# Skipping unused expert tiles at run time on all engines, and a separate semaphore for the first weight load

A Trainium2 kernel in raw Bass, reviewed for correctness before it was run.

## The reference

~~~python
import numpy as np
import jax
import jax.numpy as jnp
def _softmax(x, axis=-1):
    return jax.nn.softmax(x, axis=axis)
def _gelu(x):
    return jax.nn.gelu(x, approximate=True)
def _silu(x):
    return jax.nn.silu(x)
def _sigmoid(x):
    return jax.nn.sigmoid(x)
def _layernorm(x, axis=-1, eps=1e-05):
    m = jnp.mean(x, axis=axis, keepdims=True)
    v = jnp.var(x, axis=axis, keepdims=True)
    return (x - m) / jnp.sqrt(v + eps)
def _scatter_add(tgt, idx, src, axis=0):
    return tgt.at[idx].add(src)
def _segment_sum(src, seg, n):
    return jax.ops.segment_sum(src, seg, n)
kernel_name = 'mk_decoder_postln_d1_seqx_r2_d5625b'
def setup_inputs(seed: int=0):
    np.random.seed(seed)
    _w = jnp.asarray
    def _rec_inputs():
        import jax
        import jax.numpy as jnp
        _rk = jax.random.key(seed)
        x = 7.22e-05 + 1 * jax.random.normal(jax.random.fold_in(_rk, 1), (2, 1024, 512), jnp.float32)
        _lenS = 1024 - jax.random.randint(jax.random.fold_in(_rk, 7), (2,), 0, max(1, 1024 // 4) + 1, jnp.int32)
        _lenS2 = 2048 - jax.random.randint(jax.random.fold_in(_rk, 8), (2,), 0, max(1, 2048 // 4) + 1, jnp.int32)
        _ctx_1024P = jax.random.normal(jax.random.fold_in(_rk, 11), (2, 16, 512), jnp.float32)
        _ctx_1024c = jax.random.dirichlet(jax.random.fold_in(_rk, 511), 0.3 * jnp.ones((16,), jnp.float32), (2, 2048))
        _ctx_1024t = jnp.einsum('bsk,bkd->bsd', _ctx_1024c, _ctx_1024P)
        _ctx_1024t = _ctx_1024t * jax.lax.rsqrt(jnp.mean(jnp.square(_ctx_1024t)) + 1e-12) * 0.953939
        ctx_1024 = 4.13588e-05 + 0.999923 * (_ctx_1024t + 0.3 * jax.random.normal(jax.random.fold_in(_rk, 611), (2, 2048, 512), jnp.float32))
        _validS = jnp.arange(1024)[None, :] < _lenS[:, None]
        _validS2 = jnp.arange(2048)[None, :] < _lenS2[:, None]
        _causal = jnp.tril(jnp.ones((1024, 1024), dtype=bool))
        mask_Bx1xSxS2_ik1 = jnp.where(jnp.broadcast_to(_validS2[:, None, None, :], (2, 1, 1024, 2048)), 1, 0).astype(jnp.int32)
        return (x, ctx_1024, mask_Bx1xSxS2_ik1)
    x, ctx_1024, mask_Bx1xSxS2_ik1 = _rec_inputs()
    def _L0_attn_setup():
        import jax, jax.numpy as jnp
        import numpy as np
        D_MODEL = 512
        QHEADS = 16
        KVHEADS = 4
        G = QHEADS // KVHEADS
        D_Q = D_MODEL // QHEADS
        D_KV = D_MODEL // QHEADS * KVHEADS
        BATCH, SEQ = (2, 1024)
        def _xavier(key, shape):
            fan_out, fan_in = shape
            lim = (6.0 / (fan_in + fan_out)) ** 0.5
            return jax.random.uniform(key, shape, jnp.float32, -lim, lim)
        key = jax.random.key(seed)
        ks = jax.random.split(key, 5)
        x = jax.random.normal(ks[0], (BATCH, SEQ, D_MODEL), jnp.float32)
        wq = _xavier(ks[1], (D_MODEL, D_MODEL))
        bq = jnp.zeros((D_MODEL,), jnp.float32)
        wk = _xavier(ks[2], (D_KV, D_MODEL))
        bk = jnp.zeros((D_KV,), jnp.float32)
        wv = _xavier(ks[3], (D_KV, D_MODEL))
        bv = jnp.zeros((D_KV,), jnp.float32)
        wo = _xavier(ks[4], (D_MODEL, D_MODEL))
        bo = jnp.zeros((D_MODEL,), jnp.float32)
        return {'x': x, 'wq': wq, 'bq': bq, 'wk': wk, 'bk': bk, 'wv': wv, 'bv': bv, 'wo': wo, 'bo': bo}
    _L0_attn_all = _L0_attn_setup()
    _L0_attn_in = {k: v for k, v in _L0_attn_all.items() if k in ('wq', 'bq', 'wk', 'bk', 'wv', 'bv', 'wo', 'bo')}
    del _L0_attn_all
    def _L0_xattn_setup():
        import jax, jax.numpy as jnp
        import numpy as np
        EMB, HEADS = (512, 16)
        B, S = (4, 1024)
        key = jax.random.key(seed)
        ks = jax.random.split(key, 12)
        scale = 1.0 / np.sqrt(EMB)
        inp = {'q': jax.random.normal(ks[0], (B, S, EMB), jnp.float32), 'k': jax.random.normal(ks[1], (B, S, EMB), jnp.float32), 'v': jax.random.normal(ks[2], (B, S, EMB), jnp.float32), 'mask': jax.random.randint(ks[3], (B, 1, S, S), 0, 2, jnp.int32), 'Wq': jax.random.normal(ks[4], (EMB, EMB), jnp.float32) * scale, 'bq': jnp.zeros((EMB,), jnp.float32), 'Wk': jax.random.normal(ks[5], (EMB, EMB), jnp.float32) * scale, 'bk': jnp.zeros((EMB,), jnp.float32), 'Wv': jax.random.normal(ks[6], (EMB, EMB), jnp.float32) * scale, 'bv': jnp.zeros((EMB,), jnp.float32), 'Wo': jax.random.normal(ks[7], (EMB, EMB), jnp.float32) * scale, 'bo': jnp.zeros((EMB,), jnp.float32)}
        return inp
    _L0_xattn_all = _L0_xattn_setup()
    _L0_xattn_in = {k: v for k, v in _L0_xattn_all.items() if k in ('Wq', 'bq', 'Wk', 'bk', 'Wv', 'bv', 'Wo', 'bo')}
    del _L0_xattn_all
    def _L0_ffn_setup():
        import jax, jax.numpy as jnp
        import numpy as np
        B, S, H, E = (4, 1024, 512, 8)
        key = jax.random.key(seed)
        k1, k2, k3 = jax.random.split(key, 3)
        scale_w = 1.0 / np.sqrt(H)
        return {'x': jax.random.normal(k1, (B, S, H), dtype=jnp.float32), 'router_w': jax.random.normal(k2, (H, E), dtype=jnp.float32) * scale_w, 'router_b': jnp.zeros((E,), dtype=jnp.float32), 'expert_w': jax.random.normal(k3, (E, H, H), dtype=jnp.float32) * scale_w, 'expert_b': jnp.zeros((E, H), dtype=jnp.float32)}
    _L0_ffn_all = _L0_ffn_setup()
    _L0_ffn_in = {k: v for k, v in _L0_ffn_all.items() if k in ('router_w', 'router_b', 'expert_w', 'expert_b')}
    del _L0_ffn_all
    return {'x': x, 'ctx_1024': ctx_1024, 'mask_Bx1xSxS2_ik1': mask_Bx1xSxS2_ik1, 'L0_attn_wq': _L0_attn_in['wq'], 'L0_attn_bq': _L0_attn_in['bq'], 'L0_attn_wk': _L0_attn_in['wk'], 'L0_attn_bk': _L0_attn_in['bk'], 'L0_attn_wv': _L0_attn_in['wv'], 'L0_attn_bv': _L0_attn_in['bv'], 'L0_attn_wo': _L0_attn_in['wo'], 'L0_attn_bo': _L0_attn_in['bo'], 'L0_xattn_Wq': _L0_xattn_in['Wq'], 'L0_xattn_bq': _L0_xattn_in['bq'], 'L0_xattn_Wk': _L0_xattn_in['Wk'], 'L0_xattn_bk': _L0_xattn_in['bk'], 'L0_xattn_Wv': _L0_xattn_in['Wv'], 'L0_xattn_bv': _L0_xattn_in['bv'], 'L0_xattn_Wo': _L0_xattn_in['Wo'], 'L0_xattn_bo': _L0_xattn_in['bo'], 'L0_ffn_router_w': _L0_ffn_in['router_w'], 'L0_ffn_router_b': _L0_ffn_in['router_b'], 'L0_ffn_expert_w': _L0_ffn_in['expert_w'], 'L0_ffn_expert_b': _L0_ffn_in['expert_b']}
def reference(x, ctx_1024, mask_Bx1xSxS2_ik1, L0_attn_wq, L0_attn_bq, L0_attn_wk, L0_attn_bk, L0_attn_wv, L0_attn_bv, L0_attn_wo, L0_attn_bo, L0_xattn_Wq, L0_xattn_bq, L0_xattn_Wk, L0_xattn_bk, L0_xattn_Wv, L0_xattn_bv, L0_xattn_Wo, L0_xattn_bo, L0_ffn_router_w, L0_ffn_router_b, L0_ffn_expert_w, L0_ffn_expert_b):
    import jax
    import jax.numpy as jnp
    def _L0_attn_ref(x, wq, bq, wk, bk, wv, bv, wo, bo):
        import jax, jax.numpy as jnp
        import numpy as np
        D_MODEL = 512
        QHEADS = 16
        KVHEADS = 4
        G = QHEADS // KVHEADS
        D_Q = D_MODEL // QHEADS
        D_KV = D_MODEL // QHEADS * KVHEADS
        BATCH, SEQ = (2, 1024)
        def _xavier(key, shape):
            fan_out, fan_in = shape
            lim = (6.0 / (fan_in + fan_out)) ** 0.5
            return jax.random.uniform(key, shape, jnp.float32, -lim, lim)
        b, n, _ = x.shape
        scaling = D_Q ** (-0.5)
        q = (x @ wq.T + bq).reshape(b, n, QHEADS, D_Q).transpose(0, 2, 1, 3)
        k = (x @ wk.T + bk).reshape(b, n, KVHEADS, D_Q).transpose(0, 2, 1, 3)
        v = (x @ wv.T + bv).reshape(b, n, KVHEADS, D_Q).transpose(0, 2, 1, 3)
        q = q.reshape(b, KVHEADS, G, n, D_Q).transpose(0, 2, 1, 3, 4)
        attn = jnp.einsum('bghnd,bhsd->bghns', q, k) * scaling
        attn = jax.nn.softmax(attn, axis=-1)
        out = jnp.einsum('bghns,bhsd->bghnd', attn, v)
        out = out.transpose(0, 3, 2, 1, 4).reshape(b, n, D_MODEL)
        return out @ wo.T + bo
    def _L0_xattn_ref(q, k, v, mask, Wq, bq, Wk, bk, Wv, bv, Wo, bo):
        import jax, jax.numpy as jnp
        import numpy as np
        EMB, HEADS = (512, 16)
        B, S = (4, 1024)
        Bq, Sq, E = q.shape
        H = HEADS
        D = E // H
        Q = (q @ Wq.T + bq).reshape(Bq, Sq, H, D).transpose(0, 2, 1, 3)
        K = (k @ Wk.T + bk).reshape(Bq, -1, H, D).transpose(0, 2, 1, 3)
        V = (v @ Wv.T + bv).reshape(Bq, -1, H, D).transpose(0, 2, 1, 3)
        scores = jnp.einsum('bhqd,bhkd->bhqk', Q, K) / jnp.sqrt(jnp.float32(D))
        scores = jnp.where(mask == 1, jnp.float32(-1000000000.0), scores)
        attn = jax.nn.softmax(scores, axis=-1)
        out = jnp.einsum('bhqk,bhkd->bhqd', attn, V)
        out = out.transpose(0, 2, 1, 3).reshape(Bq, Sq, E)
        return out @ Wo.T + bo
    def _L0_ffn_ref(x, router_w, router_b, expert_w, expert_b):
        import jax, jax.numpy as jnp
        import numpy as np
        B, S, H, E = (4, 1024, 512, 8)
        b, s, h = x.shape
        xt = x.reshape(b * s, h)
        logits = xt @ router_w + router_b
        probs = jax.nn.softmax(logits, axis=-1)
        gate = jnp.max(probs, axis=-1)
        idx = jnp.argmax(probs, axis=-1)
        out_all = jnp.einsum('th,ehd->ted', xt, expert_w) + expert_b[None, :, :]
        e_out = jnp.take_along_axis(out_all, idx[:, None, None], axis=1)[:, 0, :]
        y = gate[:, None] * e_out
        return y.reshape(b, s, h)
    x = _layernorm(x + _L0_attn_ref(x, L0_attn_wq, L0_attn_bq, L0_attn_wk, L0_attn_bk, L0_attn_wv, L0_attn_bv, L0_attn_wo, L0_attn_bo), axis=-1)
    x = _layernorm(x + _L0_xattn_ref(x, ctx_1024, ctx_1024, mask_Bx1xSxS2_ik1, L0_xattn_Wq, L0_xattn_bq, L0_xattn_Wk, L0_xattn_bk, L0_xattn_Wv, L0_xattn_bv, L0_xattn_Wo, L0_xattn_bo), axis=-1)
    x = _layernorm(x + _L0_ffn_ref(x, L0_ffn_router_w, L0_ffn_router_b, L0_ffn_expert_w, L0_ffn_expert_b), axis=-1)
    return x
_drawn_inputs = setup_inputs
def setup_inputs(seed=0):
    import zlib
    import numpy as np
    out = dict(_drawn_inputs(seed))
    spreads = {'L0_attn_bq': (0.0, 0.1),
     'L0_attn_bk': (0.0, 0.1),
     'L0_attn_bv': (0.0, 0.1),
     'L0_attn_bo': (0.0, 0.1),
     'L0_xattn_bq': (0.0, 0.1),
     'L0_xattn_bk': (0.0, 0.1),
     'L0_xattn_bv': (0.0, 0.1),
     'L0_xattn_bo': (0.0, 0.1),
     'L0_ffn_router_b': (0.0, 0.1),
     'L0_ffn_expert_b': (0.0, 0.1)}
    factors = {}
    for name, (base, spread) in spreads.items():
        noise = np.random.default_rng([zlib.crc32(name.encode()), seed]).standard_normal(out[name].shape)
        drawn = base * np.exp(spread * noise) if base else spread * noise
        out[name] = jnp.asarray(drawn.astype(out[name].dtype))
    for name, factor in factors.items():
        out[name] = (out[name] * factor).astype(out[name].dtype)
    return out
~~~

## The kernel before

This version passed the check below.

Parts that the change does not touch are left out, as marked.

~~~python
from contextlib import ExitStack
import concourse.bass as bass
from concourse import mybir
F32 = mybir.dt.float32
F32R = mybir.dt.float32r
BF16 = mybir.dt.bfloat16
I32 = mybir.dt.int32
U32 = mybir.dt.uint32
ALU = mybir.AluOpType
ACT = mybir.ActivationFunctionType
AX = mybir.AxisListType
RMAX = bass.bass_isa.ReduceOp.max
ds = bass.ds
P = 128
B, S, D = 2, 1024, 512
SK = 2048
T = B * S
H, HKV, DH = 16, 4, 32
KC = D // P
GK = 256
NG = SK // GK
E = 8
XT = T // P + E - 1
R = 3 * DH
ROW = D + 4
XB, YB = 6, 4
EPS = 1e-5
SCALE = float(DH) ** -0.5
MASKED = -float(2 ** 100)
QT = S // P
NT = T // P
NB = 4
KV_ST = (4 * 3 + 2) * 16
STK = 3 * 16
BANK_S = 0
BANK_O = 4
BANK_A = 5
BANK_T = 7
BANK_L = 7
OUT_BANKS = ((2, 2), (4, 3))
BANK_Q = 4
def decoder_layer(nc, x, xT, ctxT, mask, wqT, bq, wkT, bk, wvT, bv, woT, bo,
                  xwqT, xbq, xwkT, xbk, xwvT, xbv, xwoT, xbo, rw, rb, ew, eb, out):
    with ExitStack() as ctx:
        def sb(name, shape, dt=F32):
            return ctx.enter_context(nc.sbuf_tensor(name, shape, dt))
        def sem(name):
            return ctx.enter_context(nc.semaphore(name))
        def dram(name, shape, dt=F32):
            return nc.dram_tensor(name, shape, dt, kind="Internal").ap()
        ps = ctx.enter_context(nc.psum_tensor("ps", [P, 8, 512], F32))
# ... lines 52 to 63 left out
        W = [xw[:, n * KC * D:(n + 1) * KC * D].rearrange("p (k n) -> p k n", k=KC) for n in range(5)]
# ... lines 65 to 126 left out
        chosen = sb("chosen", [P, NT, E])
        scan = sb("scan", [P, 2, 2 * NT + 1, E])
        before = scan[:, 0, NT:, :]
        many = sb("many", [P, E, NT])
        tiles = sb("tiles", [P, E])
        scan_e = sb("scan_e", [P, 2, 2 * E + 1])
        first = scan_e[:, 1, E:]
        slotf = sb("slotf", [P, NT])
        slot_u = sb("slot_u", [P, NT], U32)
        tile_e = sb("tile_e", [1, XT, E])
        tile_f = sb("tile_f", [1, XT])
        tile_i = sb("tile_i", [1, XT], I32)
        number = sb("number", [P, NT], I32)
        steps = sb("steps", [P, NT])
        iotaT = sb("iotaT", [1, XT])
        earlier = sb("earlier", [P, P])
        ones = sb("ones", [P, P])
        zeros = sb("zeros", [P, ROW])
        eps_s = sb("eps_s", [P, 1])
        names = """consts w_self xt0 xt1 xt2 xt3 bias w_out w_xq w_kv w_xo
            pj_mm pj_hi pj_done pj_st0 pj_st1 pv_st0 pv_st1
            mask_in0 mask_in1 mask_eq mask_red mask_st grp_ok grp_all flag tbl_ok
            s_stk0 s_stk1 s_stk2 s_stk3 s_score s_exp s_pv s_acc s_amm s_amax s_afin s_at s_arow s_mrow s_out s_free
            c_stk0 c_stk1 c_stk2 c_stk3 c_score c_exp c_pv c_acc c_amm c_amax c_afin c_at c_arow c_mrow c_out c_free c_mask
            r_den0 r_den1 r_rec r_out o_num0 o_num1 o_ready o_x0 o_x1 o_xb o_mm o_add o_st o_var o_sd o_rs o_y o_yst0 o_yst1 o_tr o_xt
            passed f_w f_lm f_lc f_lg f_l f_ex f_sel f_cum f_slot f_te f_ebz f_ebi f_ebs f_ebd f_zero f_sc f_xs0 f_xs1 f_xs2 f_xs3 f_xs4 f_xs5 f_tr f_xc f_mm
            f_os0 f_os1 f_os2 f_os3 f_acc f_st f_var f_sd f_rs f_n""".split()
        s = {n: sem(n) for n in names}
        kv = [{n: sem(f"{n}_kv{i}") for n in "ctx mm hi done st".split()} for i in range(4)]
        rest = [{n: sem(f"{n}_rest{b}") for n in "load free amm amax top score exp pv".split()} for b in range(B)]
        block = ctx.enter_context(nc.Block())
        JOBS = [(t, kind) for t in range(T // 512) for kind in ("k", "v", 0, 1, 2, 3)]
        HEADJOBS = [j for j, (_, kind) in enumerate(JOBS) if kind != "v"]
        QJOBS = 4 * (T // 512)
        def query_jobs(t):
            return range(max(2 * t - 8, 0), 2 * t - 6 if t < 9 else QJOBS) if t >= 4 else ()
        PJ_BANKS = BANK_A
        FIRST_MAX = 16
        FIRST_ROW = 21
        @block.sync
        def _(sp):
            sp.dma_start(W[1][:, :, 0:P], wkT.rearrange("(k p) n -> p k n", p=P)).then_inc(s["w_self"], 16)
            sp.dma_start(xt[:, :, 0:512], xT[:, 0:512].rearrange("(k p) t -> p k t", p=P)).then_inc(s["xt0"], 16)
            sp.dma_start(W[1][:, :, P:2 * P], wvT.rearrange("(k p) n -> p k n", p=P)).then_inc(s["w_self"], 16)
            sp.dma_start(W[0][:, :, :], wqT.rearrange("(k p) n -> p k n", p=P)).then_inc(s["w_self"], 16)
            for dst, src in ((bq_s, bq), (bk_s, bk)):
                sp.dma_start(dst[:, :], src).then_inc(s["bias"], 16)
            sp.dma_start(bv_s[:, :], bv.broadcast_to([P, P])).then_inc(s["bias"], 16)
            for t in range(1, 4):
                sp.dma_start(xt[:, :, t * 512:(t + 1) * 512],
                             xT[:, t * 512:(t + 1) * 512].rearrange("(k p) t -> p k t", p=P)).then_inc(s[f"xt{t}"], 16)
            def store_parts(dst, head, cols, high, low, keys, done):
                rows = dst[ds(head * R, 4 * R), cols].rearrange("(h c d) t -> c h d t", c=3, d=DH)
                for c, src in enumerate((high, low, high) if keys else (high, high, low)):
                    sp.dma_start(rows[c], src.bitcast(F32)).then_inc(done, 16)
            def load_head(pre, buf, qrow, krow, vrow, q, k, v, nk):
                sp.dma_start(qst[0:R, buf, :].bitcast(F32), q[ds(qrow, R), :]).then_inc(s[f"{pre}_stk{buf}"], 16)
                sp.dma_start(kst[0:R, buf, 0:nk].bitcast(F32), k[ds(krow, R), :]).then_inc(s[f"{pre}_stk{buf}"], 16)
                sp.dma_start(vst[:, buf, 0:nk // P, 0:DH], v[ds(vrow, P), 0:(nk // P) * DH]
                             .rearrange("p (c d) -> p c d", d=DH)).then_inc(s[f"{pre}_stk{buf}"], 16)
# ... lines 187 to 191 left out
            for j, (t, kind) in enumerate(JOBS):
# ... lines 193 to 205 left out
                if j == len(JOBS) // B - 1:
                    for n in range(2):
                        sp.wait_ge(s[f"pj_st{n}"], 48 * hj // 2)
                        sp.wait_ge(s[f"pv_st{n}"], 64 * vj // 2)
                    sp.wait_ge(s["consts"], 17)
                    for g in range(3):
                        load_head("s", g, g * R, 0, 0, q_sc, k_sc, v_sc, S)
                if j == FIRST_ROW + 1:
                    row_of_maxima("s", 0, 0)
            for dst, src in ((xbq_s, xbq), (xbk_s, xbk), (eb_in, eb)):
                sp.dma_start(dst[:, :], src).then_inc(s["bias"], 16)
            for dst, src in ((xbv_s, xbv), (bo_s[0], bo), (bo_s[1], xbo), (rb_s, rb)):
                sp.dma_start(dst[:, :], src.broadcast_to([P, src.shape[1]])).then_inc(s["bias"], 16)
            sp.dma_start(rw_s[:, :, :], rw.rearrange("(k p) e -> p k e", p=P)).then_inc(s["bias"], 16)
            for n in range(2):
                sp.wait_ge(s[f"pj_st{n}"], 48 * hj // 2)
                sp.wait_ge(s[f"pv_st{n}"], 64 * vj // 2)
            def self_load(u4, g):
                load_head("s", g, u4 * (4 * R) + g * R, u4 * R, u4 * P, q_sc, k_sc, v_sc, S)
            def self_units(j, last=False):
                for g in range(4):
                    if not (last and g > 0):
# ... lines 228 to 336 left out
            def rest_loads(b, n, h):
                r = rest[b]
                with sp.If(dense[b]):
                    with sp.Fori(1, NG) as slot:
                        sp.wait_ge(r["free"], n + slot)
                        sp.sem_inc(s["passed"], 1)
                        sp.dma_start(kx[0:R, :].bitcast(F32), xk_sc[ds(slot * H * R + (b * NG * H * R + h * R), R), :]).then_inc(r["load"], 16)
                        sp.dma_start(vx[:, :, 0:DH], xv_sc[ds(slot * H * P + (b * NG * H * P + h * P), P), :]
                                     .rearrange("p (c d) -> p c d", d=DH)).then_inc(r["load"], 16)
# ... lines 346 to 350 left out
            for b in range(B):
# ... lines 352 to 358 left out
                if b == 0:
# ... lines 360 to 363 left out
                    load_expert(3)
                def cross_units(j, last=False):
                    for g in range(4):
                        n = 14 + 14 * (4 * j + g)
# ... lines 368 to 388 left out
            sp.wait_ge(s["o_mm"], 2 * NT)
            for e in (0, 1, 4):
                load_expert(e)
            sp.wait_ge(s["o_add"], 2 * NT)
            load_expert(2)
            sp.wait_ge(s["f_ebz"], 4)
            for part in range(2):
                sp.dma_start(eb_s[part * DH:part * DH + 1, :].bitcast(F32),
                             eb_sc[part * E:(part + 1) * E, :].rearrange("(o e) n -> o (e n)", o=1)).then_inc(s["f_ebi"], 16)
            sp.wait_ge(s["f_lm"], 4)
            for e in range(5, E):
                load_expert(e)
            for n in range(XT):
                if n == 0:
                    sp.wait_ge(s["f_sc"], 16 * NT)
                if n >= XB:
                    sp.wait_ge(s[f"f_os{(n - XB) % YB}"], 16 * ((n - XB) // YB + 1))
                sp.dma_start(xs[n % XB], xs_sc[n * P:(n + 1) * P, :]).then_inc(s[f"f_xs{n % XB}"], 16)
            for n in range(YB):
                sp.wait_ge(s[f"f_os{n}"], 16 * ((XT + YB - 1 - n) // YB))
        @block.gpsimd
        def _(pool):
            nc.gpsimd.memset(ident[:, :], 0.0).then_inc(s["consts"], 1)
            nc.gpsimd.memset(neg_ident[:, :], 0.0).then_inc(s["consts"], 1)
            nc.gpsimd.memset(vst[:, :, :, :], 1.0).then_inc(s["consts"], 1)
            nc.gpsimd.memset(vx[:, :, :], 1.0).then_inc(s["consts"], 1)
            pool.wait_ge(s["consts"], 4)
            nc.gpsimd.memset(kst[96:97, :, :].bitcast(F32), -1.0).then_inc(s["consts"], 1)
            pool.wait_ge(s["consts"], 5)
            nc.gpsimd.memset(kx[96:97, :].bitcast(F32), -1.0).then_inc(s["consts"], 1)
            pool.wait_ge(s["consts"], 6)
            nc.gpsimd.memset(eps_s[:, :], EPS).then_inc(s["consts"], 1)
            pool.wait_ge(s["consts"], 7)
            nc.gpsimd.affine_select(out=ident[:, :], in_=ident[:, :], compare_op=ALU.not_equal, fill=1.0, base=0,
                                    pattern=[[-1, P]], channel_multiplier=1).then_inc(s["consts"], 1)
            nc.gpsimd.affine_select(out=neg_ident[:, :], in_=neg_ident[:, :], compare_op=ALU.not_equal, fill=MASKED, base=0,
                                    pattern=[[-1, P]], channel_multiplier=1).then_inc(s["consts"], 1)
            nc.gpsimd.iota(iota8[:, :], pattern=[[1, E]], base=0, channel_multiplier=0,
                           allow_small_or_imprecise_dtypes=True).then_inc(s["consts"], 1)
            nc.gpsimd.iota(steps[:, :], pattern=[[P, NT]], base=0, channel_multiplier=0,
                           allow_small_or_imprecise_dtypes=True).then_inc(s["consts"], 1)
            nc.gpsimd.iota(iotaT[:, :], pattern=[[1, XT]], base=0, channel_multiplier=0,
                           allow_small_or_imprecise_dtypes=True).then_inc(s["consts"], 1)
            nc.gpsimd.memset(ones[:, :], 1.0).then_inc(s["consts"], 1)
            nc.gpsimd.memset(zeros[:, :], 0.0).then_inc(s["consts"], 1)
            nc.gpsimd.iota(number[:, :], pattern=[[P, NT]], base=0, channel_multiplier=1).then_inc(s["consts"], 1)
            pool.wait_ge(s["consts"], 15)
            nc.gpsimd.iota(zeros[:, D + 1:D + 2].bitcast(I32), pattern=[[0, 1]], base=T, channel_multiplier=0).then_inc(s["consts"], 1)
            nc.gpsimd.affine_select(out=earlier[:, :], in_=ones[:, :], compare_op=ALU.is_gt, fill=0.0, base=0,
                                    pattern=[[1, P]], channel_multiplier=-1).then_inc(s["consts"], 1)
            for pre in "sc":
                pool.sem_inc(s[f"{pre}_free"], 2)
            def store_unit(pre, a, u, par):
                pool.wait_ge(s[f"{pre}_acc"], u + 2)
                pool.sem_inc(s["passed"], 1)
                pool.dma_start(att_sc[a][ds(u * P, P), :], o_stage[:, par, :]).then_inc(s[f"{pre}_out"], 16)
                pool.wait_ge(s[f"{pre}_out"], u * 16 + 16)
                pool.sem_inc(s[f"{pre}_free"], 1)
            def mask_load(i, par):
                pool.dma_start(mask_i[:, par, :], mask[ds(i * P, P), :]).then_inc(s[f"mask_in{par}"], 16)
            def mask_pair(j, last=False):
                for par in range(2):
                    i = 2 * j + par
# ... lines 452 to 455 left out
                    pool.sem_inc(s["passed"], 1)
                    nc.gpsimd.tensor_scalar(mask_b[:, par, :], mask_i[:, par, :], 1.0, None, ALU.is_equal).then_inc(s["mask_eq"], 1)
                    pool.wait_ge(s["mask_eq"], i + 1)
                    pool.sem_inc(s["passed"], 1)
                    pool.dma_start(mask_sc[ds(i * P, P), :], mask_b[:, par, :]).then_inc(s["mask_st"], 16)
                    pool.wait_ge(s["mask_st"], i * 16 + 16)
                    pool.sem_inc(s["passed"], 1)
                    store_unit("s", 0, i, par)
            pool.wait_ge(s["xt3"], 16)
            mask_load(0, 0)
            with pool.Fori(0, 7) as j:
# ... lines 467 to 471 left out
            pool.dma_start(xs_sc.rearrange("(n p) d -> p n d", p=P),
                           zeros[:, :].rearrange("p (o d) -> p o d", o=1).broadcast_to([P, XT, ROW])).then_inc(s["f_zero"], 16)
            with pool.Fori(8, 16) as j:
                for par in range(2):
                    store_unit("s", 0, 2 * j + par, par)
            def residuals(a):
                for t in range(8):
                    pool.wait_ge(s[f"o_x{t % 2}"], 64 * a + 16 * (t // 2) + 16)
                    for i in range(2):
                        nc.gpsimd.tensor_tensor(xres[a][t % 2][:, i, :], xres[a][t % 2][:, i, :], bo_s[a][:, :], ALU.add).then_inc(s["o_xb"], 1)
            pool.wait_ge(s["bias"], 16 * 11)
            residuals(0)
            with pool.Fori(0, 16) as j:
# ... lines 485 to 488 left out
            pool.sem_inc(s["passed"], 1)
            nc.gpsimd.memset(eb_s.bitcast(F32), 0.0).then_inc(s["f_ebz"], 1)
            nc.gpsimd.memset(two_ones[:, :].bitcast(F32), 0.0).then_inc(s["f_ebz"], 1)
            pool.wait_ge(s["f_ebz"], 2)
            nc.gpsimd.memset(two_ones[0:1, :].bitcast(F32), 1.0).then_inc(s["f_ebz"], 1)
            pool.wait_ge(s["f_ebz"], 3)
            nc.gpsimd.memset(two_ones[DH:DH + 1, :].bitcast(F32), 1.0).then_inc(s["f_ebz"], 1)
            pool.wait_ge(s["f_zero"], 16)
            pool.wait_ge(s["f_slot"], 1)
            for i in range(NT):
                nc.gpsimd.indirect_dma_start(xs_sc, bass.IndirectOffsetOnAxis(ap=slot_u[:, i:i + 1], axis=0), y[:, i, :], None)\
                  .then_inc(s["f_sc"], 16)
            for n in range(XT):
                pool.wait_ge(s["f_n"], n + 1)
                nc.gpsimd.indirect_dma_start(out, bass.IndirectOffsetOnAxis(ap=xs[n % XB][:, D + 1:D + 2].bitcast(U32), axis=0), ys[n % YB],
                                             None, bounds_check=T - 1, oob_is_err=False).then_inc(s[f"f_os{n % YB}"], 16)
        @block.scalar
        def _(act):
            for pre in "sc":
                act.sem_inc(s[f"{pre}_exp"], 2)
                act.sem_inc(s[f"{pre}_acc"], 1)
                act.sem_inc(s[f"{pre}_arow"], 1)
                act.sem_inc(s[f"{pre}_mrow"], 16)
            def copy_maxima(pre, n):
                act.wait_ge(s[f"{pre}_at"], n + 3)
                act.wait_ge(s[f"{pre}_mrow"], 16 * n + 16)
                nc.scalar.activation(m_row[:, :], ps[0:QT, BANK_T, 0:P], ACT.Copy).then_inc(s[f"{pre}_arow"], 1)
            act.wait_ge(s["bias"], 16 * 3)
            for n, j in enumerate(HEADJOBS):
                t, kind = JOBS[j]
# ... lines 519 to 521 left out
                bias = bk_s[:, 0:1] if kind == "k" else bq_s[:, kind:kind + 1]
                nc.scalar.activation(hi[:, n % 2, :], ps[:, j % PJ_BANKS, :], ACT.Identity, bias=bias).then_inc(s["pj_hi"], 1)
                if j == FIRST_ROW:
                    copy_maxima("s", 0)
# ... lines 526 to 531 left out
            def unit_result(pre, u, chunks, par):
                act.wait_ge(s[f"{pre}_pv"], chunks * u + chunks + 2)
                act.wait_ge(s[f"{pre}_free"], u + 1)
                nc.scalar.activation(o_stage[:, par, :], ps[:, BANK_O, :], ACT.Copy).then_inc(s[f"{pre}_acc"], 1)
            def self_units(j, last=False):
                for g in range(4):
                    u = 4 * j + g
# ... lines 539 to 543 left out
            def context_slot(k, n):
                for m in range(4):
                    act.wait_ge(k["mm"], 6 * n + m + 1)
                    act.wait_ge(k["st"], KV_ST * n + KV_ST)
                    nc.scalar.activation(hi4[:, m, :], ps[:, m, 0:GK], ACT.Identity, bias=xbk_s[:, m:m + 1]).then_inc(k["hi"], 1)
            with act.Fori(0, 6) as j:
                self_units(j)
            act.wait_ge(s["bias"], 16 * 11)
            for n in range(2):
                act.wait_ge(s[f"pj_st{n}"], 48 * 10)
            context_slot(kv[2], 0)
            act.wait_ge(kv[2]["st"], 2 * KV_ST)
            context_slot(kv[3], 0)
            self_units(6)
            self_units(7, last=True)
            def norm_stage(a):
# ... lines 560 to 566 left out
                def query_parts(t):
                    for j in query_jobs(t) if a == 0 else ():
                        act.wait_ge(s["pj_mm"], len(JOBS) + j + 1)
                        if j == 0:
                            act.wait_ge(kv[3]["st"], 2 * KV_ST)
                        if j >= 2:
                            act.wait_ge(s[f"pj_st{j % 2}"], 48 * (10 + j // 2))
                        nc.scalar.activation(hi[:, j % 2, :], ps[:, BANK_Q + j % 4, :], ACT.Identity, bias=xbq_s[:, j % 4:j % 4 + 1])\
                          .then_inc(s["pj_hi"], 1)
                def logits(q):
                    act.wait_ge(s["f_lm"], q + 1)
                    nc.scalar.activation(lgT[:, q * 512:(q + 1) * 512], ps[0:E, BANK_L, :], ACT.Copy).then_inc(s["f_lc"], 1)
                for t in range(8):
                    act.wait_ge(s["o_var"], 16 * a + 2 * t + 2)
                    nc.scalar.activation(sd[:, t % 2 * 2:t % 2 * 2 + 2, 0], mv[:, t % 2 * 2:t % 2 * 2 + 2, 1], ACT.Sqrt,
                                         bias=eps_s[:, 0:1]).then_inc(s["o_sd"], 1)
                    if t:
                        turned(t - 1)
# ... lines 585 to 596 left out
            for b in range(B):
                with act.If(dense[b]):
                    with act.Fori(0, NG - 1) as n:
                        context_slot(kv[b], n)
                    act.wait_ge(kv[b]["st"], NG * KV_ST)
                    act.sem_inc(s["passed"], 1)
            nc.scalar.activation(hi[0:E, 0, :], eb_in[:, :], ACT.Copy).then_inc(s["f_ebs"], 1)
            for b in range(B):
                for n in range(2):
                    copy_maxima("c", 16 * b + n)
                def cross_units(j, last=False):
                    for g in range(4):
                        u = 4 * j + g
# ... lines 610 to 620 left out
                                                         ps[:, BANK_S:BANK_S + 2, :], ACT.Exp, scale=SCALE).then_inc(r["exp"], 1)
                            act.wait_ge(r["pv"], 14 * u + 15)
                            act.sem_inc(s["passed"], 1)
                        if not (last and g >= 2):
                            copy_maxima("c", n + 2)
                        unit_result("c", n, 2, g % 2)
                with act.Fori(0, 3) as j:
                    cross_units(j)
                cross_units(3, last=True)
            norm_stage(1)
            act.wait_ge(s["f_l"], 3)
            nc.scalar.activation(ex[:, :, :], lg[:, :, :], ACT.Exp).then_inc(s["f_ex"], 1)
            def root(n):
                act.wait_ge(s["f_var"], n + 1)
                nc.scalar.activation(sd[:, n % 4, 0:1], mv[:, n % 4, 1:2], ACT.Sqrt, bias=eps_s[:, 0:1]).then_inc(s["f_sd"], 1)
            for n in range(XT):
                act.wait_ge(s["f_tr"], n + 1)
                if n >= 2:
                    act.wait_ge(s["f_mm"], n - 1)
                nc.scalar.activation(xsT[:, n % 2, :, :], ps[:, 4 + n % 2, :].rearrange("p (k t) -> p k t", k=KC), ACT.Copy)\
                  .then_inc(s["f_xc"], 1)
                if n >= 3:
                    root(n - 3)
            for n in range(XT - 3, XT):
                root(n)
        @block.tensor
        def _(pe):
            for pre in "sc":
                pe.sem_inc(s[f"{pre}_pv"], 2)
                pe.sem_inc(s[f"{pre}_at"], 2)
            for r in rest:
                pe.sem_inc(r["free"], 1)
                pe.sem_inc(r["pv"], 1)
            mm = nc.tensor.matmul
            def scores(bank, st_buf, q_buf, c, masked=None):
                for half in range(2):
                    cols = slice(half * 512, half * 512 + 512)
# ... lines 658 to 663 left out
                return last
            def weighted(v_buf, par, first, stop):
                for half in range(2):
                    last = mm(ps[64 * half:64 * half + 64, BANK_O, :], v_buf, probs[:, par, half * 512:half * 512 + 512],
# ... lines 668 to 670 left out
                pe.wait_ge(s[f"{pre}_afin"], n + 2)
                pe.wait_ge(s[f"{pre}_arow"], n + 1)
                nc.tensor.transpose(ps[0:QT, BANK_T, 0:P], m_fin[:, par, :], ident[:, :]).then_inc(s[f"{pre}_at"], 1)
            def self_max(n, buf, i):
                for half in range(2):
                    pe.wait_ge(s["s_amax"], 16 * n + 2 * i + half + 1)
                    mm(ps[:, BANK_A + half, :], qst[0:96, buf, i * P:(i + 1) * P],
                       kst[0:96, buf, half * 512:half * 512 + 512], start=True, stop=True).then_inc(s["s_amm"], 1)
            for j, (t, kind) in enumerate(JOBS):
                if j >= PJ_BANKS:
                    pe.wait_ge(s["pj_done"], j - PJ_BANKS + 1)
                if j == 0:
                    pe.wait_ge(s["w_self"], 48)
                if kind == "k":
                    pe.wait_ge(s[f"xt{t}"], 16)
                if j == FIRST_MAX:
                    pe.wait_ge(s["consts"], 17)
                    for n in range(2):
                        pe.wait_ge(s[f"s_stk{n}"], STK)
                if j == FIRST_ROW:
                    transpose_maxima("s", 0, 0)
                bank = j % PJ_BANKS
                for half in range(2):
                    if kind == "v":
                        for i in range(2 * half, 2 * half + 2):
# ... lines 696 to 707 left out
            pe.wait_ge(s["pj_done"], len(JOBS))
            def self_units(j, last=False):
                for g in range(4):
                    u = 4 * j + g
# ... lines 712 to 714 left out
                    for c in range(QT + 1):
# ... lines 716 to 725 left out
                        if ahead and c < QT:
                            if c == 0:
                                pe.wait_ge(s[f"s_stk{buf2}"], STK * (j + (g + 2) // 4) + STK)
                            self_max(u + 2, buf2, c)
            def context_slot(k_, n, buf, bank_free=None):
                pe.wait_ge(k_["ctx"], 16 * n + 16)
                for m in range(4):
                    if bank_free is not None:
                        pe.wait_ge(bank_free, m + 2)
                    for k in range(KC):
                        last = mm(ps[:, m, 0:GK], W[0][:, k, m * P:(m + 1) * P], cx[buf][:, k, :], start=(k == 0), stop=(k == KC - 1))
                    last.then_inc(k_["mm"], 1)
                for c in range(2):
                    if bank_free is not None:
                        pe.wait_ge(bank_free, c + 6)
                    for k in range(KC):
                        last = mm(ps[:, BANK_A + c, :], cx[buf][:, k, c * P:(c + 1) * P], W[1][:, k, :], start=(k == 0), stop=(k == KC - 1))
                    last.then_inc(k_["mm"], 1)
            with pe.Fori(0, 6) as j:
                self_units(j)
            pe.wait_ge(s["w_kv"], 32)
            pe.wait_ge(s["s_amax"], 16 * 26 + 2)
            context_slot(kv[2], 0, 0)
# ... lines 749 to 840 left out
            for b in range(B):
# ... lines 842 to 846 left out
                for n in range(2):
                    transpose_maxima("c", 16 * b + n, n)
                def cross_units(j, last=False):
                    for g in range(4):
                        u = 4 * j + g
# ... lines 852 to 867 left out
                        pe.wait_ge(s["c_exp"], 2 * n + 3)
                        weighted(vst[:, g, 0, :], 0, True, True).then_inc(s["c_pv"], 1)
                        r = rest[b]
                        taken = before + 7 if ahead else before
                        with pe.If(dense[b]):
                            with pe.Fori(0, NG - 1) as sl:
                                pe.wait_ge(r["load"], sl * 48 + taken * 48 + 48)
                                for c in range(2):
                                    scores(BANK_S, kx, g, c, masked=mx).then_inc(r["score"], 1)
                                    pe.wait_ge(r["exp"], 14 * u + sl * 2 + c + 1)
                                    weighted(vx[:, c, :], 0, False, True).then_inc(r["pv"], 1)
                                pe.wait_ge(r["pv"], 14 * u + sl * 2 + 3)
                                pe.sem_inc(r["free"], 1)
                        pe.wait_ge(s["c_exp"], 2 * n + 4)
                        weighted(vst[:, g, 1, :], 1, False, True).then_inc(s["c_pv"], 1)
                        if ahead:
                            transpose_maxima("c", n + 2, g % 2)
# ... lines 885 to 890 left out
                last = nc.tensor.transpose(ps[:, BANK_L, i * E:(i + 1) * E], lgT[:, i * P:(i + 1) * P], ident[0:E, 0:E])
            last.then_inc(s["f_lg"], 1)
            pe.wait_ge(s["f_sel"], 1)
            mm(ps[:, 2, 0:NT * E], earlier[:, :], chosen[:, :, :].rearrange("p i e -> p (i e)"), start=True, stop=True).then_inc(s["f_cum"], 1)
            mm(ps[:, 3, 0:NT * E], ones[:, :], chosen[:, :, :].rearrange("p i e -> p (i e)"), start=True, stop=True).then_inc(s["f_cum"], 1)
            def turn(n):
                pe.wait_ge(s[f"f_xs{n % XB}"], 16 * (n // XB) + 16)
                if n >= 2:
                    pe.wait_ge(s["f_xc"], n - 1)
                for k in range(KC):
                    last = nc.tensor.transpose(ps[:, 4 + n % 2, k * P:(k + 1) * P], xs[n % XB][:, k * P:(k + 1) * P], ident[:, :])
                last.then_inc(s["f_tr"], 1)
            turn(0)
            turn(1)
            pe.wait_ge(s["f_te"], 1)
            pe.wait_ge(s["f_ebi"], 32)
            pe.wait_ge(s["f_w"], 16 * E)
            for n in range(XT):
                expert = pe.value_load(tile_i[0:1, n:n + 1], min_val=0, max_val=E - 1)
                pe.wait_ge(s["f_xc"], n + 1)
                if n >= 4:
                    pe.wait_ge(s["f_acc"], n - 3)
                for k in range(KC):
                    mm(ps[:, n % 4, :], xsT[:, n % 2, k, :], xw[:, ds(expert * (KC * D) + k * D, D)], start=(k == 0), stop=True,
                       skip_group_check=True)
                last = mm(ps[:, n % 4, :], two_ones[:, :], eb_s[:, ds(expert * D, D)], start=False, stop=True, skip_group_check=True)
                last.then_inc(s["f_mm"], 1)
                if n + 2 < XT:
                    turn(n + 2)
        @block.vector
        def _(dve):
            for pre in "sc":
                dve.sem_inc(s[f"{pre}_amax"], 2)
                dve.sem_inc(s[f"{pre}_afin"], 1)
            for k in kv:
                dve.sem_inc(k["done"], 1)
                dve.sem_inc(k["st"], KV_ST)
            for r in rest:
                dve.sem_inc(r["amax"], 1)
            dve.sem_inc(s["mask_red"], 2)
            dve.wait_ge(s["bias"], 16 * 3)
            def invert_sums(a, b):
                dve.wait_ge(s[f"r_den{b}"], 16 * a + 16)
                nc.vector.reciprocal(den_s[:, b, :], den_s[:, b, :]).then_inc(s["r_rec"], 1)
            def final_max(pre, n, par, src):
                dve.wait_ge(s[f"{pre}_at"], n + 1)
# ... lines 937 to 954 left out
            for j, (t, kind) in enumerate(JOBS):
                first_max(j, 0)
                if kind == "v":
# ... lines 958 to 960 left out
                    nc.vector.tensor_tensor(v_stage[:, v % 2, :].rearrange("p (i n) -> p i n", i=4),
                                            ps[:, j % PJ_BANKS, :].rearrange("p (i n) -> p i n", i=4),
                                            bv_s[:, :].rearrange("p (o n) -> p o n", o=1).broadcast_to([P, 4, P]),
                                            ALU.add).then_inc(s["pj_done"], 1)
                    v += 1
                else:
# ... lines 967 to 1146 left out
            dve.wait_ge(s["f_l"], 2)
            nc.vector.tensor_tensor(lg[:, :, :], lg[:, :, :], per_token(top[:, :]), ALU.subtract).then_inc(s["f_l"], 1)
            dve.wait_ge(s["f_ex"], 1)
            for i in range(NT):
# ... lines 1151 to 1170 left out
            flag(nc.vector.reduce_sum(scan_e[:, 0, E + 1:], many[:, :, :], AX.X))
            for n, d in enumerate((1, 2, 4)):
                flag(nc.vector.tensor_tensor(scan_e[:, (n + 1) % 2, E:], scan_e[:, n % 2, E:], scan_e[:, n % 2, E - d:2 * E + 1 - d], ALU.add))
            flag(nc.vector.tensor_scalar(tiles[:, :], first[:, 0:E], float(P), None, ALU.mult))
            flag(nc.vector.tensor_tensor(lg[:, :, :], ps[:, 2, 0:NT * E].rearrange("p (i e) -> p i e", i=NT), before[:, 0:NT, :], ALU.add))
            flag(nc.vector.tensor_tensor(lg[:, :, :], lg[:, :, :], per_expert(tiles[:, :]), ALU.add))
            flag(nc.vector.tensor_tensor(lg[:, :, :], lg[:, :, :], chosen[:, :, :], ALU.mult))
            flag(nc.vector.reduce_sum(slotf[:, :], lg[:, :, :], AX.X))
            nc.vector.tensor_copy(slot_u[:, :], slotf[:, :]).then_inc(s["f_slot"], 1)
            flag(nc.vector.tensor_tensor(tile_e[:, :, :], iotaT[:, :].rearrange("p (n o) -> p n o", o=1).broadcast_to([1, XT, E]),
                                         first[0:1, 0:E].rearrange("p (o e) -> p o e", o=1).broadcast_to([1, XT, E]), ALU.is_ge))
            flag(nc.vector.reduce_sum(tile_f[:, :], tile_e[:, :, :], AX.X))
            nc.vector.tensor_scalar(tile_i[:, :], tile_f[:, :], -1.0, None, ALU.add).then_inc(s["f_te"], 1)
            for n in range(XT + 1):
                if n < XT:
                    dve.wait_ge(s["f_mm"], n + 1)
                    if n >= YB:
                        dve.wait_ge(s[f"f_os{n % YB}"], 16 * (n // YB))
                    nc.vector.scalar_tensor_tensor(out=ys[n % YB], in0=ps[:, n % 4, :], scalar=xs[n % XB][:, D:D + 1],
                                                   in1=xs[n % XB][:, 0:D], op0=ALU.mult, op1=ALU.add).then_inc(s["f_acc"], 1)
                if n >= 1:
                    m = n - 1
                    dve.wait_ge(s["f_sd"], m + 1)
                    nc.vector.reciprocal(sd[:, m % 4, 1:2], sd[:, m % 4, 0:1]).then_inc(s["f_rs"], 1)
                    dve.wait_ge(s["f_rs"], m + 1)
                    nc.vector.tensor_scalar(ys[m % YB], ys[m % YB], mv[:, m % 4, 0:1], sd[:, m % 4, 1:2],
                                            ALU.subtract, ALU.mult).then_inc(s["f_n"], 1)
                if n < XT:
                    dve.wait_ge(s["f_acc"], n + 1)
                    nc.vector.bn_stats(st[:, n % 4, :], ys[n % YB]).then_inc(s["f_st"], 1)
                    dve.wait_ge(s["f_st"], n + 1)
                    if n >= 4:
                        dve.wait_ge(s["f_n"], n - 3)
                    nc.vector.bn_aggr(mv[:, n % 4, :], st[:, n % 4, :]).then_inc(s["f_var"], 1)
def kernel(**inputs):
    import numpy as _np
    import concourse.bacc as _bacc
    from concourse import mybir as _mybir
    from concourse.bass_utils import run_bass_kernel_spmd as _run
    a = {k: _np.asarray(v) for k, v in inputs.items()}
    def column(v, n):
        return v.reshape(n, -1).T
    def turned(m):
        return m.reshape(-1, m.shape[-1]).T
    laid = {
        "x": a["x"].reshape(T, D), "xT": turned(a["x"]), "ctxT": turned(a["ctx_1024"]),
# ... lines 1217 to 1226 left out
    for name, v in laid.items():
        v = _np.ascontiguousarray(v)
        arrays[f"{name}_dram"] = v
        args.append(nc.dram_tensor(f"{name}_dram", v.shape, _mybir.dt.from_np(v.dtype), kind="ExternalInput").ap())
    args.append(nc.dram_tensor("out_dram", (T, D), F32, kind="ExternalOutput").ap())
# ... lines 1232 to 1235 left out
~~~

## The change

The expert stage reserves 23 token tiles, enough for the worst split of 2048 tokens over 8 experts, yet a given routing usually fills fewer. A new row `tile_u` marks the tiles that hold tokens. Every engine loads the marks of tiles 16 to 22 into registers and wraps its work on those tiles in a run-time `If`, so empty tiles cost no load, transpose, matmul, norm or store. The key-projection weights also get their own semaphore `w_k`, so the first job can start before the value and query weights have landed.

~~~diff
--- before.py
+++ after.py
@@ -1,5 +1,5 @@
-from contextlib import ExitStack
+from contextlib import ExitStack, nullcontext
 import concourse.bass as bass
 from concourse import mybir
 F32 = mybir.dt.float32
 F32R = mybir.dt.float32r
@@ -135,16 +135,17 @@
         slot_u = sb("slot_u", [P, NT], U32)
         tile_e = sb("tile_e", [1, XT, E])
         tile_f = sb("tile_f", [1, XT])
         tile_i = sb("tile_i", [1, XT], I32)
+        tile_u = sb("tile_u", [1, XT], I32)
         number = sb("number", [P, NT], I32)
         steps = sb("steps", [P, NT])
         iotaT = sb("iotaT", [1, XT])
         earlier = sb("earlier", [P, P])
         ones = sb("ones", [P, P])
         zeros = sb("zeros", [P, ROW])
         eps_s = sb("eps_s", [P, 1])
-        names = """consts w_self xt0 xt1 xt2 xt3 bias w_out w_xq w_kv w_xo
+        names = """consts w_k w_self xt0 xt1 xt2 xt3 bias w_out w_xq w_kv w_xo
             pj_mm pj_hi pj_done pj_st0 pj_st1 pv_st0 pv_st1
             mask_in0 mask_in1 mask_eq mask_red mask_st grp_ok grp_all flag tbl_ok
             s_stk0 s_stk1 s_stk2 s_stk3 s_score s_exp s_pv s_acc s_amm s_amax s_afin s_at s_arow s_mrow s_out s_free
             c_stk0 c_stk1 c_stk2 c_stk3 c_score c_exp c_pv c_acc c_amm c_amax c_afin c_at c_arow c_mrow c_out c_free c_mask
@@ -162,11 +163,16 @@
             return range(max(2 * t - 8, 0), 2 * t - 6 if t < 9 else QJOBS) if t >= 4 else ()
         PJ_BANKS = BANK_A
         FIRST_MAX = 16
         FIRST_ROW = 21
+        def used_tiles(eng):
+            eng.wait_ge(s["f_te"], 1)
+            return [None] * NT + [eng.value_load(tile_u[0:1, n:n + 1], min_val=0, max_val=1) for n in range(NT, XT)]
+        def where_used(eng, used, n):
+            return eng.If(used[n]) if n >= NT else nullcontext()
         @block.sync
         def _(sp):
-            sp.dma_start(W[1][:, :, 0:P], wkT.rearrange("(k p) n -> p k n", p=P)).then_inc(s["w_self"], 16)
+            sp.dma_start(W[1][:, :, 0:P], wkT.rearrange("(k p) n -> p k n", p=P)).then_inc(s["w_k"], 16)
             sp.dma_start(xt[:, :, 0:512], xT[:, 0:512].rearrange("(k p) t -> p k t", p=P)).then_inc(s["xt0"], 16)
             sp.dma_start(W[1][:, :, P:2 * P], wvT.rearrange("(k p) n -> p k n", p=P)).then_inc(s["w_self"], 16)
             sp.dma_start(W[0][:, :, :], wqT.rearrange("(k p) n -> p k n", p=P)).then_inc(s["w_self"], 16)
             for dst, src in ((bq_s, bq), (bk_s, bk)):
@@ -397,16 +403,19 @@
                              eb_sc[part * E:(part + 1) * E, :].rearrange("(o e) n -> o (e n)", o=1)).then_inc(s["f_ebi"], 16)
             sp.wait_ge(s["f_lm"], 4)
             for e in range(5, E):
                 load_expert(e)
+            used = used_tiles(sp)
+            sp.wait_ge(s["f_sc"], 16 * NT)
             for n in range(XT):
-                if n == 0:
-                    sp.wait_ge(s["f_sc"], 16 * NT)
-                if n >= XB:
-                    sp.wait_ge(s[f"f_os{(n - XB) % YB}"], 16 * ((n - XB) // YB + 1))
-                sp.dma_start(xs[n % XB], xs_sc[n * P:(n + 1) * P, :]).then_inc(s[f"f_xs{n % XB}"], 16)
-            for n in range(YB):
-                sp.wait_ge(s[f"f_os{n}"], 16 * ((XT + YB - 1 - n) // YB))
+                with where_used(sp, used, n):
+                    if n >= XB:
+                        sp.wait_ge(s[f"f_os{(n - XB) % YB}"], 16 * ((n - XB) // YB + 1))
+                    sp.dma_start(xs[n % XB], xs_sc[n * P:(n + 1) * P, :]).then_inc(s[f"f_xs{n % XB}"], 16)
+            for n in range(NT - YB, XT):
+                with where_used(sp, used, n):
+                    sp.wait_ge(s[f"f_os{n % YB}"], 16 * (n // YB + 1))
+                    sp.sem_inc(s["passed"], 1)
         @block.gpsimd
         def _(pool):
             nc.gpsimd.memset(ident[:, :], 0.0).then_inc(s["consts"], 1)
             nc.gpsimd.memset(neg_ident[:, :], 0.0).then_inc(s["consts"], 1)
@@ -497,12 +506,15 @@
             pool.wait_ge(s["f_slot"], 1)
             for i in range(NT):
                 nc.gpsimd.indirect_dma_start(xs_sc, bass.IndirectOffsetOnAxis(ap=slot_u[:, i:i + 1], axis=0), y[:, i, :], None)\
                   .then_inc(s["f_sc"], 16)
+            used = used_tiles(pool)
             for n in range(XT):
-                pool.wait_ge(s["f_n"], n + 1)
-                nc.gpsimd.indirect_dma_start(out, bass.IndirectOffsetOnAxis(ap=xs[n % XB][:, D + 1:D + 2].bitcast(U32), axis=0), ys[n % YB],
-                                             None, bounds_check=T - 1, oob_is_err=False).then_inc(s[f"f_os{n % YB}"], 16)
+                with where_used(pool, used, n):
+                    pool.wait_ge(s["f_n"], n + 1)
+                    nc.gpsimd.indirect_dma_start(out, bass.IndirectOffsetOnAxis(ap=xs[n % XB][:, D + 1:D + 2].bitcast(U32), axis=0),
+                                                 ys[n % YB], None, bounds_check=T - 1, oob_is_err=False)\
+                      .then_inc(s[f"f_os{n % YB}"], 16)
         @block.scalar
         def _(act):
             for pre in "sc":
                 act.sem_inc(s[f"{pre}_exp"], 2)
@@ -629,21 +641,22 @@
                 cross_units(3, last=True)
             norm_stage(1)
             act.wait_ge(s["f_l"], 3)
             nc.scalar.activation(ex[:, :, :], lg[:, :, :], ACT.Exp).then_inc(s["f_ex"], 1)
-            def root(n):
-                act.wait_ge(s["f_var"], n + 1)
-                nc.scalar.activation(sd[:, n % 4, 0:1], mv[:, n % 4, 1:2], ACT.Sqrt, bias=eps_s[:, 0:1]).then_inc(s["f_sd"], 1)
-            for n in range(XT):
-                act.wait_ge(s["f_tr"], n + 1)
-                if n >= 2:
-                    act.wait_ge(s["f_mm"], n - 1)
-                nc.scalar.activation(xsT[:, n % 2, :, :], ps[:, 4 + n % 2, :].rearrange("p (k t) -> p k t", k=KC), ACT.Copy)\
-                  .then_inc(s["f_xc"], 1)
+            used = used_tiles(act)
+            for n in range(XT + 3):
+                if n < XT:
+                    with where_used(act, used, n):
+                        act.wait_ge(s["f_tr"], n + 1)
+                        if n >= 2:
+                            act.wait_ge(s["f_mm"], n - 1)
+                        nc.scalar.activation(xsT[:, n % 2, :, :], ps[:, 4 + n % 2, :].rearrange("p (k t) -> p k t", k=KC), ACT.Copy)\
+                          .then_inc(s["f_xc"], 1)
                 if n >= 3:
-                    root(n - 3)
-            for n in range(XT - 3, XT):
-                root(n)
+                    m = n - 3
+                    with where_used(act, used, m):
+                        act.wait_ge(s["f_var"], m + 1)
+                        nc.scalar.activation(sd[:, m % 4, 0:1], mv[:, m % 4, 1:2], ACT.Sqrt, bias=eps_s[:, 0:1]).then_inc(s["f_sd"], 1)
         @block.tensor
         def _(pe):
             for pre in "sc":
                 pe.sem_inc(s[f"{pre}_pv"], 2)
@@ -679,9 +692,11 @@
             for j, (t, kind) in enumerate(JOBS):
                 if j >= PJ_BANKS:
                     pe.wait_ge(s["pj_done"], j - PJ_BANKS + 1)
                 if j == 0:
-                    pe.wait_ge(s["w_self"], 48)
+                    pe.wait_ge(s["w_k"], 16)
+                if j == 1:
+                    pe.wait_ge(s["w_self"], 32)
                 if kind == "k":
                     pe.wait_ge(s[f"xt{t}"], 16)
                 if j == FIRST_MAX:
                     pe.wait_ge(s["consts"], 17)
@@ -899,25 +914,27 @@
                     pe.wait_ge(s["f_xc"], n - 1)
                 for k in range(KC):
                     last = nc.tensor.transpose(ps[:, 4 + n % 2, k * P:(k + 1) * P], xs[n % XB][:, k * P:(k + 1) * P], ident[:, :])
                 last.then_inc(s["f_tr"], 1)
+            used = used_tiles(pe)
             turn(0)
             turn(1)
-            pe.wait_ge(s["f_te"], 1)
             pe.wait_ge(s["f_ebi"], 32)
             pe.wait_ge(s["f_w"], 16 * E)
             for n in range(XT):
-                expert = pe.value_load(tile_i[0:1, n:n + 1], min_val=0, max_val=E - 1)
-                pe.wait_ge(s["f_xc"], n + 1)
-                if n >= 4:
-                    pe.wait_ge(s["f_acc"], n - 3)
-                for k in range(KC):
-                    mm(ps[:, n % 4, :], xsT[:, n % 2, k, :], xw[:, ds(expert * (KC * D) + k * D, D)], start=(k == 0), stop=True,
-                       skip_group_check=True)
-                last = mm(ps[:, n % 4, :], two_ones[:, :], eb_s[:, ds(expert * D, D)], start=False, stop=True, skip_group_check=True)
-                last.then_inc(s["f_mm"], 1)
+                with where_used(pe, used, n):
+                    expert = pe.value_load(tile_i[0:1, n:n + 1], min_val=0, max_val=E - 1)
+                    pe.wait_ge(s["f_xc"], n + 1)
+                    if n >= 4:
+                        pe.wait_ge(s["f_acc"], n - 3)
+                    for k in range(KC):
+                        mm(ps[:, n % 4, :], xsT[:, n % 2, k, :], xw[:, ds(expert * (KC * D) + k * D, D)], start=(k == 0), stop=True,
+                           skip_group_check=True)
+                    last = mm(ps[:, n % 4, :], two_ones[:, :], eb_s[:, ds(expert * D, D)], start=False, stop=True, skip_group_check=True)
+                    last.then_inc(s["f_mm"], 1)
                 if n + 2 < XT:
-                    turn(n + 2)
+                    with where_used(pe, used, n + 2):
+                        turn(n + 2)
         @block.vector
         def _(dve):
             for pre in "sc":
                 dve.sem_inc(s[f"{pre}_amax"], 2)
@@ -1179,30 +1196,35 @@
             nc.vector.tensor_copy(slot_u[:, :], slotf[:, :]).then_inc(s["f_slot"], 1)
             flag(nc.vector.tensor_tensor(tile_e[:, :, :], iotaT[:, :].rearrange("p (n o) -> p n o", o=1).broadcast_to([1, XT, E]),
                                          first[0:1, 0:E].rearrange("p (o e) -> p o e", o=1).broadcast_to([1, XT, E]), ALU.is_ge))
             flag(nc.vector.reduce_sum(tile_f[:, :], tile_e[:, :, :], AX.X))
-            nc.vector.tensor_scalar(tile_i[:, :], tile_f[:, :], -1.0, None, ALU.add).then_inc(s["f_te"], 1)
+            flag(nc.vector.tensor_scalar(tile_i[:, :], tile_f[:, :], -1.0, None, ALU.add))
+            nc.vector.tensor_scalar(tile_u[:, :], iotaT[:, :], first[0:1, E:E + 1], None, ALU.is_lt).then_inc(s["f_te"], 1)
+            used = used_tiles(dve)
             for n in range(XT + 1):
                 if n < XT:
-                    dve.wait_ge(s["f_mm"], n + 1)
-                    if n >= YB:
-                        dve.wait_ge(s[f"f_os{n % YB}"], 16 * (n // YB))
-                    nc.vector.scalar_tensor_tensor(out=ys[n % YB], in0=ps[:, n % 4, :], scalar=xs[n % XB][:, D:D + 1],
-                                                   in1=xs[n % XB][:, 0:D], op0=ALU.mult, op1=ALU.add).then_inc(s["f_acc"], 1)
+                    with where_used(dve, used, n):
+                        dve.wait_ge(s["f_mm"], n + 1)
+                        if n >= YB:
+                            dve.wait_ge(s[f"f_os{n % YB}"], 16 * (n // YB))
+                        nc.vector.scalar_tensor_tensor(out=ys[n % YB], in0=ps[:, n % 4, :], scalar=xs[n % XB][:, D:D + 1],
+                                                       in1=xs[n % XB][:, 0:D], op0=ALU.mult, op1=ALU.add).then_inc(s["f_acc"], 1)
                 if n >= 1:
                     m = n - 1
-                    dve.wait_ge(s["f_sd"], m + 1)
-                    nc.vector.reciprocal(sd[:, m % 4, 1:2], sd[:, m % 4, 0:1]).then_inc(s["f_rs"], 1)
-                    dve.wait_ge(s["f_rs"], m + 1)
-                    nc.vector.tensor_scalar(ys[m % YB], ys[m % YB], mv[:, m % 4, 0:1], sd[:, m % 4, 1:2],
-                                            ALU.subtract, ALU.mult).then_inc(s["f_n"], 1)
+                    with where_used(dve, used, m):
+                        dve.wait_ge(s["f_sd"], m + 1)
+                        nc.vector.reciprocal(sd[:, m % 4, 1:2], sd[:, m % 4, 0:1]).then_inc(s["f_rs"], 1)
+                        dve.wait_ge(s["f_rs"], m + 1)
+                        nc.vector.tensor_scalar(ys[m % YB], ys[m % YB], mv[:, m % 4, 0:1], sd[:, m % 4, 1:2],
+                                                ALU.subtract, ALU.mult).then_inc(s["f_n"], 1)
                 if n < XT:
-                    dve.wait_ge(s["f_acc"], n + 1)
-                    nc.vector.bn_stats(st[:, n % 4, :], ys[n % YB]).then_inc(s["f_st"], 1)
-                    dve.wait_ge(s["f_st"], n + 1)
-                    if n >= 4:
-                        dve.wait_ge(s["f_n"], n - 3)
-                    nc.vector.bn_aggr(mv[:, n % 4, :], st[:, n % 4, :]).then_inc(s["f_var"], 1)
+                    with where_used(dve, used, n):
+                        dve.wait_ge(s["f_acc"], n + 1)
+                        nc.vector.bn_stats(st[:, n % 4, :], ys[n % YB]).then_inc(s["f_st"], 1)
+                        dve.wait_ge(s["f_st"], n + 1)
+                        if n >= 4:
+                            dve.wait_ge(s["f_n"], n - 3)
+                        nc.vector.bn_aggr(mv[:, n % 4, :], st[:, n % 4, :]).then_inc(s["f_var"], 1)
 def kernel(**inputs):
     import numpy as _np
     import concourse.bacc as _bacc
     from concourse import mybir as _mybir
~~~

## The check

The check is the build for the chip, then a run in the instruction-level simulator with its race detector on. The run must end, and the outputs must be finite and agree with the reference within bounds. The ways it can end:

A. it passes
B. a data race: two accesses to the same memory (SBUF, PSUM or DRAM) that nothing orders, a PSUM bank conflict among them
C. a semaphore race: a wait that different increments can meet, or an increment or clear that is not ordered with a wait and can change what the wait sees
D. deadlock or hang: instructions wait on each other for ever, whether the build finds the cycle, the simulator stops, or the run times out
E. NaN or inf turns up in an output or on the way
F. wrong values: finite, but they differ from the reference by more than the check allows
G. a read of memory that was never written or still holds another tile's data, or an access out of bounds
H. the build refuses the kernel: no space, an operand or instruction that the hardware rules do not allow, or a check of the builder such as low-precision accumulation
I. the chip stops the program with an error

## The review, before the run

**Is the mark right?** `first = scan_e[:, 1, E:]` has nine columns: a leading zero, then the eight tile counts, scanned with steps 1, 2 and 4. The scan covers a window of eight, so column 8 sums columns 1 to 8, which is all the counts. The three steps write buffers 1, 0, 1, so the result lies in buffer 1. `first[0:1, E:E + 1]` is therefore the total tile count. It is written by the same instructions as the columns already in use, and `flag` orders it. `is_lt` against `iotaT` gives 1 for n < total. The total is at least 16, since 2048 = 16·128, and at most floor((2048 + 8·127)/128) = 23. Tiles below `NT` may run unconditionally, and the used tiles form a prefix.

**Visibility of `tile_i` and `tile_u`.** `f_te` has moved from the write of `tile_i` to the write of `tile_u`. `tile_i` is now inside `flag(...)`. Neighbouring code relies on `flag` to wait, for example where `slot_u` reads `slotf`. `tile_i` is thus complete before the `tile_u` instruction raises `f_te`. All six readers go through `eng.wait_ge(s["f_te"], 1)`, and neither row is rewritten.

The vector engine needs `f_lg`, `f_ex` and `f_cum` on its way there. Scalar issues the `Exp` before `used_tiles(act)`. The tensor engine issues the transposes that raise `f_lg` and both `f_cum` matmuls before `used_tiles(pe)`. Sync has already issued its expert and bias loads. Pool waits only after its scatters, which need `f_slot`, raised earlier. No cycle.

**Counts when the total is U, 16 ≤ U ≤ 23.** Every guarded wait of tile n names increments of tiles at or below n. Examples are `f_mm` at n−1, `f_acc` and `f_n` at n−3, and `f_os` of n−4 or n−6. With a prefix, all of these ran. At n = U the vector engine skips its first and last parts but still normalises m = U−1. Scalar still takes root m = n−3 after its copies stop, because the loop runs to `XT + 3` and the guard is on m. The guard on `turn(n + 2)` uses tile n+2, matching sync's load.

**Final drain.** The loop starts at n = 12 and waits for 64 on `f_os0..3`, then for 80 and 96 in the guarded tiles. With U = 23 the last waits are 96 on `f_os0..2` and 80 on `f_os3`, equal to the old totals. Scatter n+4 is issued only after the vector engine has waited for scatter n, so increments of different scatters cannot mix. The wait that ends an `If` body is followed by `sem_inc(passed)`, as elsewhere in the kernel.

**Buffers.** `xs`, `ys`, `xsT`, `sd`, `mv` and PSUM banks 0–5 keep the old order and waits. Moving `turn(0)` behind `f_te` only adds ordering.

**Skipped output.** Unused tiles held only rows with index T, which the bounds check drops, so no output row is lost.

**Weights.** Job 0 is "k" and reads only `W[1][:, :, 0:P]`, covered by `w_k` ≥ 16. Job 1 is "v" and waits for `w_self` ≥ 32, which is both remaining loads. The query jobs follow it. The regions are disjoint.

**Resources.** There are 118 named semaphores plus 20 and 16. `tile_u` adds 92 bytes per partition. Seven more register values live across branches on each engine.

**Least trusted place.** `used_tiles` together with `eng.If(used[n])` on every engine deserves the least trust: register pressure, the form of the condition, and an indirect DMA inside a branch on pool. `If(dense[b])` is already used on sync, scalar and tensor, and pool already issues DMAs inside loops. The visible code does not prove the rest.

Chances: A 82%, B 3%, C 3%, D 4%, E 0.5%, F 1%, G 0.5%, H 5%, I 1%.

Forecast: A

## The result

The version passed the check.

## Which parts matter

Each of these was run through the same check:

- the change without its part at lines 501 to 645 (from `for n in range(XT):`) of the kernel before: deadlocked ("DeadlockException: Deadlock detected! / simulate(): machine quiescent with 7 timeline(s) still parked — deadlock: /   core 0 I-14113: parked on SemWait { wait: SyncWait { sync_type: semaphore, id: 215, ant_name: Some("f_sd"), wait_mode: sem_ge_imm, wait_value: Some(18), wait_reg: None }, receive_overhead_ns: 7 }")
- the change without its part at lines 909 to 1204 (from `expert = pe.value_load(tile_i[0:1, n:n + 1], min_val=0, max_val=E - 1)`) of the kernel before: read memory that it had not written, or went out of bounds ("RuntimeError: Attempt to read data for sbuf tensor tile_u (id: 65) accessed memory that's uninitialized")

## Why

**What the left-out runs decide.** Five instruction streams have to agree on which tiles exist: sync, pool, scalar, tensor and vector, and vector also writes the mark. Two runs removed part of that agreement.

In the first, pool's scatter loop and scalar's copy-and-root loop were the old, unguarded ones. The run stopped with a wait on `f_sd` for 18. The only printed wait on it is vector's `dve.wait_ge(s["f_sd"], m + 1)`, so m = 17, which stands in vector's trip 18. On scalar, root 17 comes in trip 20, after that trip's copy, which first needs `f_tr` ≥ 21 and `f_mm` ≥ 19. Tile 17's `f_var` precedes vector's parked wait, and `f_mm` 19 needs only earlier copies, so what is missing is `f_tr` 21. That is `turn(20)`, which tensor guards and skipped. Copy 19 needed `f_tr` ≥ 20, so `turn(19)` ran. By this count the checked routing fills U = 20 tiles: 16 to 19 are taken and 20 to 22 skipped. The increment was not late; no engine would ever issue it.

In the second, the tensor loop's guards, the write of `tile_u` and vector's guards were missing. `f_te` then came from the write of `tile_i`, which let the wait in `used_tiles` pass on another engine, and the read of `tile_u` was refused as uninitialized. An increment tells of the instruction that carries it, and not of a write that comes after it. In the full version that increment is on the `tile_u` write, after `flag(...)` around `tile_i`.

**Counts when tiles are skipped.** The used tiles are a prefix, since the mark is `iotaT` < `first[0:1, E:E + 1]`, the total. A guarded wait of tile n names only tiles up to n, so all those increments occur. The offset stages carry their own guard: `where_used(act, used, m)` with m = n − 3 in a loop to `XT + 3`, `where_used(dve, used, m)` with m = n − 1, and `where_used(pe, used, n + 2)` around `turn(n + 2)`. With U = 20, one guard on n around both copy and root would drop the roots of tiles 17, 18 and 19 and leave `f_sd` at 17 (not run).

**The final drain.** With U = 20 each of `f_os0..3` receives five increments of 16, that is 80. The new loop waits for 64 on tiles 12 to 15 and for 80 on tiles 16 to 19. The old loop would ask for 96 on `f_os0..2` and hang (not run).

**Buffer reuse.** `ys` keeps its wait of `16 * (n // YB)`: tile 19 needs `f_os3` ≥ 64, from tiles 3, 7, 11 and 15. `xs` keeps its wait on tile n − 6: tile 19 needs `f_os1` ≥ 64, from tiles 1, 5, 9 and 13. Both are reached.

**Weights.** Job 0 is the key projection and waits for `w_k` ≥ 16, which covers the key columns; its matmuls are among the lines left out, and the run reported no race on the other columns. Job 1 waits for `w_self` ≥ 32, the whole of the two remaining loads. Keeping 48 would hang (not run). Using 16 on one shared semaphore would be unsafe: the Trainium skill's page "DMA: Bandwidth & Descriptors" says that two transfers in flight on one semaphore can fill each other's count.

**Not settled.** No run isolates the weight semaphore, sync's part, or the guards of tensor and vector one by one. In the first left-out run pool and scalar were removed together. By the code, pool alone would also stop, at `f_n` ≥ 21 (not run). Routings with U = 16 or 23 were not shown.

## On a chip

The pass says nothing about whether the skipping saves time: every engine now pays for seven more register loads and for guarded blocks, from seven on pool to 21 on vector. The Trainium skill's "Advanced Engine Details and Errata" gives about 108 ns for a compare-and-branch, and no timing of this kernel is shown. That the branches behave on a chip as simulated rests on nothing shown.

## The review in hindsight

The forecast was right. The deciding step was the count for a general total U: "Every guarded wait of tile n names increments of tiles at or below n", together with the remark that scalar "still takes root m = n−3 after its copies stop, because the loop runs to `XT + 3` and the guard is on m". The first left-out run broke at that spot: with scalar's guards gone, its copy of tile 20 stood in front of root 17 and vector's wait for `f_sd` 18 was never met.

The visibility step agrees with the pass. The review tied `f_te` to the write of `tile_u`; the second left-out run took that write away altogether, so it shows that the row is needed and does not test where the increment stands.

The place it trusted least, the registers and `If` on every engine with an indirect DMA inside a branch on pool, built and ran.

## What to carry to other kernels

When work is skipped at run time on several engines, check on every engine that each wait for a skipped item and each increment of it sit under the same mark; an unguarded stream can wait for an increment that no engine issues. Check also that the counts still hold: the absolute counts here stay right because the used tiles are a prefix. Stages that lag or lead the loop need a guard on their own item number, and final waits must count only the items that ran. When a new value is to be read behind an existing semaphore, check that the increment is on the last write and that any earlier writes made by another engine or a DMA were waited for before it.
